# A change to a kernel

A Trainium2 kernel in Tile for eight cores. Each change is traced through the code before it is run; then its result is given, and at the end why.

## The inputs

From the reference program:

~~~python
kernel_name = 'mk_early_fusion_d1_tok_img2048_r4_0b6e7c'
~~~

The reference program's inputs, by name, type and shape, before any split over the cores:

~~~text
x: bfloat16 [8, 256, 64, 2]
txt: bfloat16 [8, 128, 512]
L0_tok_log_dt: bfloat16 [256]
L0_tok_B_ri: bfloat16 [256, 64, 2]
L0_tok_inv_A_real: bfloat16 [256, 64]
L0_tok_A_imag: bfloat16 [256, 64]
L0_attn_Wq: bfloat16 [512, 512]
L0_attn_Wk: bfloat16 [128, 512]
L0_attn_Wv: bfloat16 [128, 512]
L0_attn_Wo: bfloat16 [512, 512]
L0_ffn_gate_w: bfloat16 [64, 512]
L0_ffn_w_gate: bfloat16 [64, 512, 352]
L0_ffn_w_up: bfloat16 [64, 512, 352]
L0_ffn_w_down: bfloat16 [64, 352, 512]
L0_ffn_sw_gate: bfloat16 [512, 704]
L0_ffn_sw_up: bfloat16 [512, 704]
L0_ffn_sw_down: bfloat16 [704, 512]
~~~

## The kernel

This version passes the check below.

~~~python
import numpy as np
import concourse.bass as bass
from concourse import mybir
F32 = mybir.dt.float32
F16 = mybir.dt.float16
BF = mybir.dt.bfloat16
ALU = mybir.AluOpType
ACT = mybir.ActivationFunctionType
AX = mybir.AxisListType
ET = mybir.EngineType
GROUPS = [list(range(8))]
PIECES = (4, 4, 2, 2)
ALL = ("core_a", "core_b", "hbm")
def input_shard_spec():
    return {
        "x": (None, ALL, None, None),
        "txt": (ALL, None, None),
        "L0_tok_log_dt": (ALL,),
        "L0_tok_B_ri": (ALL, None, None),
        "L0_tok_inv_A_real": (ALL, None),
        "L0_tok_A_imag": (ALL, None),
        "L0_ffn_w_gate": (ALL, None, None),
        "L0_ffn_w_up": (ALL, None, None),
        "L0_ffn_w_down": (ALL, None, None),
    }
def _bf16(a):
    import ml_dtypes
    return np.ascontiguousarray(a).astype(ml_dtypes.bfloat16)
def _consts():
    c = {}
    sx = np.zeros((128, 2, 4, 16), np.float32)
    for b in range(4):
        for h in range(32):
            sx[b * 32 + h, h // 16, b, h % 16] = 1
    c["cb"] = _bf16(np.concatenate([np.eye(128), sx.reshape(128, 128), np.tile(np.eye(16), (8, 1))], 1))
    inv = 1.0 / 10000.0 ** (np.arange(0, 32, 2, dtype=np.float32) / 32)
    fr = np.arange(384, dtype=np.float32)[:, None] * inv[None, :].astype(np.float32)
    emb = np.concatenate([fr, fr], -1)
    cos, sin = np.cos(emb).T, np.sin(emb).T.copy()
    sin[:16] *= -1
    c["rope"] = np.concatenate([np.tile(cos, (4, 1)), np.tile(sin, (4, 1))], 1).astype(np.float32)
    s1 = np.tile(np.repeat(np.arange(1, 65), 2), 4)
    off = np.zeros((128, 64), np.float32)
    for r in range(8):
        for r2 in range(r + 1, 8):
            for e in range(8):
                off[r * 8 + e, r2 * 8 + e] = 1
    c["ch"] = np.concatenate([np.eye(128), np.tile(s1, (128, 1)), off], 1).astype(np.float16)
    gx = np.zeros((128, 3, 8, 4, 3), np.float32)
    for t in range(3):
        for r in range(8):
            gx[:, t, r, :, 2] = ((r % 4) * 384 + np.arange(128) * 3 + t)[:, None]
    c["gx"] = gx.reshape(128, 288).astype(np.float16)
    ind = np.zeros((8, 128, 10), np.float32)
    ind[:, :, :8] = np.eye(8)[:, None, :]
    ind[:, 0::2, 8] = 1
    ind[:, 1::2, 9] = 1
    c["ind"] = ind
    return c
def kernel(tc, ins, outs):
    nc = tc.nc
    out = outs[0]
    V, A, P, T, S = nc.vector, nc.scalar, nc.gpsimd, nc.tensor, nc.sync
    C = {k: nc.inline_tensor(v, name="c_" + k) for k, v in _consts().items()}
    x_d = nc.dram_tensor("x_d", [8, 128, 1536], F16)
    base_d = nc.dram_tensor("base_d", [16, 8, 1536], BF)
    a2a_h = nc.dram_tensor("a2a_h", [8, 8, 2, 1024], F16)
    with tc.sbuf_pool(name="sb", bufs=1) as sb, tc.sbuf_pool(name="wk", bufs=2) as wk, \
            tc.manual_schedule(engines={ET.SP, ET.PE, ET.DVE, ET.Activation}):
        ps_cm = tc.psum_pool(name="ps", bufs=1)
        ps = ps_cm.__enter__()
        def mm_ps(dt=F32, shape=(128, 512)):
            return ps.tile(list(shape), dt, name="mm", tag="mm", bufs=1)
        def s_ps(dt=F32, shape=(128, 512)):
            return ps.tile(list(shape), dt, name="sp", tag="sp", bufs=3)
        tp_ps = s_ps
        def warm(dst, n):
            for _ in range(n):
                T.matmul(dst, id16, ch[:, 128:640], start=True, stop=True)
        def big_ps(dt=F32, shape=(128, 2, 512)):
            return ps.tile(list(shape), dt, name="big", tag="big", bufs=2)
        ew_cm = tc.sbuf_pool(name="ew", bufs=1)
        ew = ew_cm.__enter__()
        par = ew.tile([32, 257], BF, name="par")
        S.dma_start(out=par[:, 0:64], in_=ins["L0_tok_inv_A_real"][:, :])
        S.dma_start(out=par[:, 256:257], in_=ins["L0_tok_log_dt"][:].rearrange("(h o) -> h o", o=1))
        S.dma_start(out=par[:, 64:128], in_=ins["L0_tok_A_imag"][:, :])
        S.dma_start(out=par[:, 128:256], in_=ins["L0_tok_B_ri"][:, :, :].rearrange("h n r -> h (n r)"))
        cb = sb.tile([128, 272], BF, name="cb")
        A.dma_start(out=cb[:], in_=C["cb"][:, :])
        idb = cb[:, 0:128]
        sx = cb[:, 128:256].rearrange("p (t f) -> p t f", t=2)
        xin = ew.tile([128, 2, 128], BF, name="xin")
        A.dma_start(out=xin[:], in_=ins["x"][:, :, :, :].rearrange("(t b) h n r -> t (b h) (n r)", t=2).rearrange("t p f -> p t f"))
        txt = sb.tile([128, 512], BF, name="txt")
        S.dma_start(out=txt[:], in_=ins["txt"][:, :, :].rearrange("o p f -> (o p) f"))
        wq = ew.tile([128, 4, 512], BF, name="wq")
        S.dma_start(out=wq[:], in_=ins["L0_attn_Wq"][:, :].rearrange("(c p) h -> p c h", p=128))
        wk_ = ew.tile([128, 512], BF, name="wk_")
        S.dma_start(out=wk_[:], in_=ins["L0_attn_Wk"][:, :])
        ch = sb.tile([128, 704], F16, name="ch")
        S.dma_start(out=ch[:], in_=C["ch"][:, :])
        id16 = ch[:, 0:128]
        iota = ch[:, 128:640].rearrange("p (q s g) -> p q s g", q=4, g=2)
        offm = ch[0:64, 640:704]
        wv = ew.tile([128, 512], BF, name="wv")
        S.dma_start(out=wv[:], in_=ins["L0_attn_Wv"][:, :])
        gw = ew.tile([64, 512], BF, name="gw")
        S.dma_start(out=gw[:], in_=ins["L0_ffn_gate_w"][:, :])
        wo = ew.tile([128, 4, 512], BF, name="wo")
        S.dma_start(out=wo[:], in_=ins["L0_attn_Wo"][:, :].rearrange("(c p) h -> p c h", p=128))
        rope = ew.tile([128, 2, 384], F32, name="rope")
        S.dma_start(out=rope[:], in_=C["rope"][:, :].rearrange("p (t f) -> p t f", t=2))
        pid = S.partition_id()
        ind = sb.tile([128, 10], F32, name="ind")
        S.dma_start(out=ind[:], in_=C["ind"][bass.ds(pid, 1), :, :].rearrange("o p f -> (o p) f"))
        swg = sb.tile([128, 4, 704], BF, name="swg")
        swu = sb.tile([128, 4, 704], BF, name="swu")
        swd = sb.tile([128, 6, 512], BF, name="swd")
        wg = sb.tile([128, 8, 4, 352], BF, name="wg")
        wu = sb.tile([128, 8, 4, 352], BF, name="wu")
        wd = sb.tile([128, 8, 3, 512], BF, name="wd")
        gx = sb.tile([128, 3, 8, 4, 3], F16, name="gx")
        S.dma_start(out=gx[:].rearrange("p a b c d -> p (a b c d)"), in_=C["gx"][:, :])
        mgE = sb.tile([64, 776], F16, name="mgE")
        ones16 = sb.tile([128, 128], F16, name="ones16")
        P.memset(ones16[:], 1.0)
        c1 = sb.tile([64, 8], BF, name="c1")
        P.memset(c1[:], 0.0)
        zero16 = sb.tile([128, 12], F16, name="zero16")
        P.memset(zero16[:], 0.0)
        onesf = sb.tile([64, 384], F16, name="onesf")
        P.memset(onesf[:], 1.0)
        amz = [sb.tile([128, 768], BF, name="amz%d" % i) for i in range(2)]
        for i in range(2):
            P.memset(amz[i][:], 0.0)
        negh = sb.tile([128, 3], F32, name="negh")
        P.memset(negh[:], -0.5)
        sm_cm = tc.sbuf_pool(name="ssm", bufs=1)
        sm_ = sm_cm.__enter__()
        pp = mm_ps()
        for hp in range(2):
            o = slice(64 * hp, 64 * hp + 64)
            sel = sx[0:32, hp, 0:16]
            T.matmul(pp[o, 0:16], par[:, 0:64], sel, start=True, stop=True)
            T.matmul(pp[o, 16:32], par[:, 64:128], sel, start=True, stop=True)
            T.matmul(pp[o, 32:48], par[:, 128:256:2], sel, start=True, stop=True)
            T.matmul(pp[o, 48:64], par[:, 129:256:2], sel, start=True, stop=True)
            T.matmul(pp[o, 64:80], par[:, 256:257].to_broadcast([32, 64]), sel, start=True, stop=True)
        ct = mm_ps()
        for hp in range(2):
            o = slice(64 * hp, 64 * hp + 64)
            for ri in range(2):
                for t in range(2):
                    q = (ri * 2 + t) * 64
                    T.matmul(ct[o, q:q + 64], xin[:, t, ri:128:2], sx[:, hp, :], start=True, stop=True)
        pr = sm_.tile([128, 80], F32, name="pr")
        V.tensor_copy(pr[:], pp[:, 0:80])
        cx = sm_.tile([128, 2, 8, 16], F32, name="cx")
        A.copy(cx[:], ct[:, 0:256].rearrange("p (r b j) -> p r b j", r=2, b=8))
        sm = sm_.tile([128, 16, 16], F32, name="sm")
        (dt_, na, zi, zn, u, zi2, den, inv, z2, k2, er, ei, t0, t1, fr, fi) = [sm[:, i, :] for i in range(16)]
        A.activation(dt_, pr[:, 64:80], ACT.Exp)
        A.activation(na, pr[:, 0:16], ACT.Exp)
        wqT = ew.tile([128, 4, 512], BF, name="wqT")
        wqR = ew.tile([128, 4, 512], BF, name="wqR")
        wkT = ew.tile([128, 4, 128], BF, name="wkT")
        wkR = ew.tile([128, 4, 128], BF, name="wkR")
        wvT = ew.tile([128, 4, 128], BF, name="wvT")
        woT = ew.tile([128, 4, 512], BF, name="woT")
        gwT = sb.tile([128, 4, 64], BF, name="gwT")
        def wtrans(src, np_=128):
            p = s_ps(BF, (128, 4, np_))
            for kc in range(4):
                T.transpose(p[:, kc, :], src[:, kc * 128:(kc + 1) * 128], idb[0:np_, 0:np_])
            return p
        wqv = wqT[:].rearrange("p k (j g d) -> p k j g d", j=4, g=4)
        wqr = wqR[:].rearrange("p k (j g s d) -> p k j g s d", j=4, g=4, s=2)
        for c in range(4):
            p = wtrans(wq[:, c, :])
            A.copy(wqv[:, :, :, c, :], p[:].rearrange("p k (j d) -> p k j d", j=4))
            for h in range(2):
                A.copy(wqr[:, :, :, c, h, :], p[:].rearrange("p k (j s d) -> p k j s d", j=4, s=2)[:, :, :, 1 - h, :])
        p = wtrans(wk_[:])
        A.copy(wkT[:], p[:])
        for h in range(2):
            A.copy(wkR[:].rearrange("p c (g s d) -> p c g s d", g=4, s=2)[:, :, :, h, :],
                   p[:].rearrange("p c (g s d) -> p c g s d", g=4, s=2)[:, :, :, 1 - h, :])
        p = wtrans(wv[:])
        A.copy(wvT[:], p[:])
        p = wtrans(gw[:], 64)
        A.copy(gwT[:], p[:])
        def ln_stats(h):
            st = wk.tile([128, 6], F32, name="lnst", bufs=3)
            mv = wk.tile([128, 2], F32, name="lnmv", bufs=3)
            rs = wk.tile([128, 1], F32, name="lnrs", bufs=3)
            V.bn_stats(st[:], h)
            V.bn_aggr(mv[:], st[:])
            V.tensor_scalar(rs[:], mv[:, 1:2], 1e-5, None, ALU.add)
            P.tensor_tensor(rs[:], rs[:], negh[:, 0:1], ALU.pow)
            return mv, rs
        def ln_apply(dst, h, mv, rs):
            V.tensor_scalar(dst, h, mv[:, 0:1], rs[:], ALU.subtract, ALU.mult)
        def xtrans(xn, dst, i, ti, cp=None):
            p = tp_ps(F16, (128, 4, 128))
            for kc in range(4):
                T.transpose(p[:, kc, :], xn[:, i, kc * 128:(kc + 1) * 128], id16)
            (cp or A.copy)(dst[:, :, ti * 128:(ti + 1) * 128], p[:])
        V.scalar_tensor_tensor(zi, pr[:, 16:32], 0.5, dt_, ALU.mult, ALU.mult)
        V.scalar_tensor_tensor(zn, na, 0.5, dt_, ALU.mult, ALU.mult)
        V.tensor_scalar(u, zn, 1.0, None, ALU.add)
        V.tensor_tensor(zi2, zi, zi, ALU.mult)
        V.tensor_tensor(den, u, u, ALU.mult)
        V.tensor_tensor(den, den, zi2, ALU.add)
        V.reciprocal(inv, den)
        V.tensor_tensor(z2, zn, zn, ALU.mult)
        V.tensor_tensor(z2, z2, zi2, ALU.add)
        V.tensor_scalar(z2, z2, -1.0, 1.0, ALU.mult, ALU.add)
        dd = sm_.tile([128, 9, 2, 16], F32, name="dd")
        V.tensor_tensor(dd[:, 0, 0], z2, inv, ALU.mult)
        V.scalar_tensor_tensor(dd[:, 0, 1], zi, 2.0, inv, ALU.mult, ALU.mult)
        V.scalar_tensor_tensor(k2, dt_, 2.0, inv, ALU.mult, ALU.mult)
        V.tensor_tensor(er, u, k2, ALU.mult)
        V.tensor_tensor(ei, zi, k2, ALU.mult)
        br, bi = pr[:, 32:48], pr[:, 48:64]
        V.tensor_tensor(t0, br, er, ALU.mult)
        V.tensor_tensor(t1, bi, ei, ALU.mult)
        V.tensor_tensor(fr, t0, t1, ALU.subtract)
        V.tensor_tensor(t0, br, ei, ALU.mult)
        V.tensor_tensor(t1, bi, er, ALU.mult)
        V.tensor_tensor(fi, t0, t1, ALU.add)
        sq = sm_.tile([128, 2, 16], F32, name="sq")
        for k in range(8):
            V.tensor_tensor(sq[:], dd[:, k], dd[:, k], ALU.mult)
            V.scalar_tensor_tensor(dd[:, k + 1, 1], dd[:, k, 0], 2.0, dd[:, k, 1], ALU.mult, ALU.mult)
            V.tensor_tensor(dd[:, k + 1, 0], sq[:, 0], sq[:, 1], ALU.subtract)
        W = sm_.tile([128, 2, 16, 32], F32, name="W")
        Wh = sm_.tile([128, 2, 16, 64], F16, name="Wh")
        wt1 = sm_.tile([128, 2, 16, 32], F32, name="wt1")
        wt2 = sm_.tile([128, 2, 16, 32], F32, name="wt2")
        cxt = cx[:].rearrange("p r b j -> p r j b")
        def bc(ap, k, n=2):
            return ap.unsqueeze(1).unsqueeze(3).to_broadcast([128, n, 16, k])
        P.tensor_tensor(wt1[:, :, :, 0:8], cxt, bc(fr, 8), ALU.mult)
        P.tensor_tensor(wt2[:, :, :, 0:8], cxt, bc(fi, 8), ALU.mult)
        P.tensor_tensor(W[:, 0, :, 0:8], wt1[:, 0, :, 0:8], wt2[:, 1, :, 0:8], ALU.subtract)
        P.tensor_tensor(W[:, 1, :, 0:8], wt1[:, 1, :, 0:8], wt2[:, 0, :, 0:8], ALU.add)
        for lv in range(2):
            k = 8 << lv
            P.tensor_tensor(wt1[:, :, :, 0:k], W[:, :, :, 0:k], bc(dd[:, 6 + lv, 0], k), ALU.mult)
            P.tensor_tensor(wt2[:, :, :, 0:k], W[:, :, :, 0:k], bc(dd[:, 6 + lv, 1], k), ALU.mult)
            P.tensor_tensor(W[:, 0, :, k:2 * k], wt1[:, 0, :, 0:k], wt2[:, 1, :, 0:k], ALU.subtract)
            P.tensor_tensor(W[:, 1, :, k:2 * k], wt1[:, 1, :, 0:k], wt2[:, 0, :, 0:k], ALU.add)
        Q = sm_.tile([128, 2, 16, 32], F32, name="Q")
        Qh = sm_.tile([128, 2, 16, 64], F16, name="Qh")
        qt1 = sm_.tile([128, 2, 16, 32], F32, name="qt1")
        qt2 = sm_.tile([128, 2, 16, 32], F32, name="qt2")
        V.memset(Q[:, 0, :, 0:1], 1.0)
        V.memset(Q[:, 1, :, 0:1], 0.0)
        V.tensor_copy(Q[:, :, :, 1:2], dd[:, 0].unsqueeze(3))
        for lv in range(1, 6):
            k = 1 << lv
            V.tensor_tensor(qt1[:, :, :, 0:k], Q[:, :, :, 0:k], bc(dd[:, lv, 0], k), ALU.mult)
            V.tensor_tensor(qt2[:, :, :, 0:k], Q[:, :, :, 0:k], bc(dd[:, lv, 1], k), ALU.mult)
            dst = Q if lv < 5 else Qh
            V.tensor_tensor(dst[:, 0, :, k:2 * k], qt1[:, 0, :, 0:k], qt2[:, 1, :, 0:k], ALU.subtract)
            V.tensor_tensor(dst[:, 1, :, k:2 * k], qt1[:, 1, :, 0:k], qt2[:, 0, :, 0:k], ALU.add)
        A.copy(Qh[:, :, :, 0:32], Q[:])
        A.copy(Wh[:, 0, :, 0:32], W[:, 0])
        A.mul(Wh[:, 1, :, 0:32], W[:, 1], -1.0)
        P.tensor_tensor(wt1[:], W[:], bc(dd[:, 8, 0], 32), ALU.mult)
        wop = ew.tile([128, 4, 4, 4, 32], BF, name="wop")
        P.tensor_copy(wop[:], wo[:].rearrange("p c (g j d) -> p c j g d", g=4, j=4))
        V.tensor_tensor(wt2[:], W[:], bc(dd[:, 8, 1], 32), ALU.mult)
        V.tensor_tensor(Wh[:, 0, :, 32:64], wt1[:, 0], wt2[:, 1], ALU.subtract)
        V.scalar_tensor_tensor(Wh[:, 1, :, 32:64], wt1[:, 1], -1.0, wt2[:, 0], ALU.mult, ALU.subtract)
        Y = sm_.tile([128, 1024], F16, name="Y")
        yps = [[s_ps(), s_ps()], [s_ps(), mm_ps()]]
        for jj in range(2):
            for j in range(8 * jj, 8 * jj + 8):
                for r in range(2):
                    for hp in range(2):
                        o = slice(64 * hp, 64 * hp + 64)
                        dst = yps[jj][hp][o, (j % 8) * 64:(j % 8) * 64 + 64]
                        T.matmul(dst, Wh[o, r, j, :], Qh[o, r, j, :], start=(r == 0), stop=(r == 1))
            V.tensor_copy(Y[0:64, 512 * jj:512 * jj + 512], yps[jj][0][0:64])
            A.copy(Y[64:128, 512 * jj:512 * jj + 512], yps[jj][1][64:128])
        xnt = ew.tile([128, 1, 512], F16, name="xnt")
        mvr = ln_stats(txt[:])
        ln_apply(xnt[:, 0, :], txt[:], *mvr)
        with tc.collective(replica_groups=GROUPS, shared_outs=[a2a_h[:, :, :, :]], sems=1) as cc:
            inc = cc.remote_dma_broadcast_einops(a2a_h[:, :, :, :], Y[:], remote_sem=cc.sems[0],
                                                 rearrange="R (t a S) f -> S a R t f", sizes={"t": 2, "a": 8})
            cc.wait_inc(cc.sems[0], inc, acquire=[a2a_h[:, :, :, :]])
        sm_cm.__exit__(None, None, None)
        att_cm = tc.sbuf_pool(name="att", bufs=1, reuse_waits="tile")
        att = att_cm.__enter__()
        hs = [att.tile([128, 512], F16, name="hs%d" % i) for i in range(2)]
        for i in range(2):
            (S, A)[i].dma_start(out=hs[i][:].rearrange("p (a q) -> p a q", a=8),
                                in_=a2a_h[:, 4 * i:4 * i + 4].rearrange("a r t (j q) -> (r t j) a q", j=16))
        S.dma_start(out=swg[:], in_=ins["L0_ffn_sw_gate"][:, :].rearrange("(c p) i -> p c i", p=128))
        S.dma_start(out=swu[:], in_=ins["L0_ffn_sw_up"][:, :].rearrange("(c p) i -> p c i", p=128))
        S.dma_start(out=swd[:, 0:5, :], in_=ins["L0_ffn_sw_down"][0:640, :].rearrange("(c p) i -> p c i", p=128))
        S.dma_start(out=swd[0:64, 5, :], in_=ins["L0_ffn_sw_down"][640:704, :])
        for e in range(8):
            S.dma_start(out=wg[:, e], in_=ins["L0_ffn_w_gate"][e].rearrange("(c p) i -> p c i", p=128))
            S.dma_start(out=wu[:, e], in_=ins["L0_ffn_w_up"][e].rearrange("(c p) i -> p c i", p=128))
            S.dma_start(out=wd[:, e, 0:2], in_=ins["L0_ffn_w_down"][e, 0:256].rearrange("(c p) i -> p c i", p=128))
            S.dma_start(out=wd[0:96, e, 2], in_=ins["L0_ffn_w_down"][e, 256:352])
        hres = [hs[0][:], hs[1][:], txt[:]]
        xT = att.tile([128, 4, 384], F16, name="xT")
        xtrans(xnt, xT, 0, 2)
        for c in range(4):
            p = s_ps(BF, (128, 4, 128))
            for j in range(4):
                T.transpose(p[:, j, :], wop[:, c, j].rearrange("p g d -> p (g d)"), idb)
            A.copy(woT[:, :, c * 128:(c + 1) * 128], p[:])
        warm(s_ps()[:], 9)
        st2 = [ln_stats(hres[i]) for i in range(2)]
        for i in range(2):
            xns = att.tile([128, 1, 512], F16, name="xns", bufs=2)
            ln_apply(xns[:, 0, :], hres[i], *st2[i])
            xtrans(xns, xT, 0, i, V.tensor_copy if i else A.copy)
        qT = att.tile([128, 4, 384], F16, name="qT")
        kT = att.tile([128, 384], F16, name="kT")
        vv = att.tile([128, 3, 4, 33], F16, name="vv")
        P.memset(vv[:], 1.0)
        nmx = att.tile([128, 4, 3, 4, 32], F16, name="nmx")
        P.memset(nmx[:], 0.0)
        negm = att.tile([128, 4, 384], F16, name="negm")
        oT = att.tile([128, 4, 384], F16, name="oT")
        scale = 32.0 ** -0.5
        def proj_rope(dst, w, wr, parts):
            a = big_ps()
            for kc in range(4):
                T.matmul(a[:, 0, 0:384], w[:, kc, :], xT[:, kc, :], start=(kc == 0), stop=(kc == 3))
            for kc in range(4):
                T.matmul(a[:, 1, 0:384], wr[:, kc, :], xT[:, kc, :], start=(kc == 0), stop=(kc == 3))
            t = att.tile([128, 2, 384], F32, name="rt", bufs=2)
            if parts:
                n = 384 // parts
                for i in range(parts):
                    o = slice(i * n, i * n + n)
                    V.tensor_tensor(t[:, :, o], a[:, :, o], rope[:, :, o], ALU.mult)
                    V.tensor_tensor(dst[:, o], t[:, 0, o], t[:, 1, o], ALU.add)
            else:
                A.copy(t[:], a[:, :, 0:384])
                rope_pool(dst, t)
        def rope_pool(dst, t):
            P.tensor_tensor(t[:], t[:], rope[:], ALU.mult)
            P.tensor_tensor(dst, t[:, 0], t[:, 1], ALU.add)
        def proj_q(j, parts=0):
            proj_rope(qT[:, j, :], wqT[:, :, j * 128:(j + 1) * 128], wqR[:, :, j * 128:(j + 1) * 128], parts)
        halves = {}
        def proj_half(j, h):
            p = mm_ps()
            for kc in range(4):
                T.matmul(p[:, 0:384], (wqT, wqR)[h][:, kc, j * 128:(j + 1) * 128], xT[:, kc, :], start=(kc == 0), stop=(kc == 3))
            if h == 0:
                halves[j] = att.tile([128, 2, 384], F32, name="rt", bufs=2)
            A.copy(halves[j][:, h], p[:, 0:384])
            if h:
                rope_pool(qT[:, j, :], halves[j])
        def proj_v(t):
            p = mm_ps()
            for kc in range(4):
                T.matmul(p[:, 0:128], xT[:, kc, t * 128:(t + 1) * 128], wvT[:, kc, :], start=(kc == 0), stop=(kc == 3))
            A.copy(vv[:, t, :, 0:32], p[:, 0:128].rearrange("p (g d) -> p g d", g=4))
        def s_unit(j, u):
            qt, pr_ = u // 2, u % 2
            for g in (2 * pr_, 2 * pr_ + 1):
                a = s_ps()
                o = slice(32 * g, 32 * g + 32)
                T.matmul(a[:, 0:384], qT[o, j, qt * 128:(qt + 1) * 128], kT[o, :], start=True, stop=True)
                V.tensor_reduce(nmx[:, j, qt, g, 0:1], a[:, 0:384], op=ALU.max, axis=AX.X, negate=True)
        def neg_max(j):
            p = mm_ps(F16, (128, 3, 128))
            for qt in range(3):
                T.transpose(p[:, qt, :], nmx[:, j, qt].rearrange("p g d -> p (g d)"), id16)
            A.copy(negm[:, j, :], p[:].rearrange("p a b -> p (a b)"))
        def e_unit(j, u):
            kt, pr_ = u // 2, 1 - u % 2
            a = big_ps()
            if (j, u) in fill:
                for f in fill[j, u]:
                    f()
            else:
                warm(a[:, 0, :], 1)
            for gg in range(2):
                o = slice(32 * (2 * pr_ + gg), 32 * (2 * pr_ + gg) + 32)
                T.matmul(a[:, gg, 0:384], kT[o, kt * 128:(kt + 1) * 128], qT[o, j, :], start=True, stop=False)
            for gg in range(2):
                o = slice(32 * (2 * pr_ + gg), 32 * (2 * pr_ + gg) + 32)
                T.matmul(a[:, gg, 0:384], ones16[o, :], negm[o, j, :], start=False, stop=True)
            pt = att.tile([128, 2, 384], F16, name="pt", bufs=12)
            A.activation(pt[:], a[:, :, 0:384], ACT.Exp, scale=scale)
            return (kt, pr_), pt
        def av_mm(dst, j, qt):
            for g in range(4):
                for kt in range(3):
                    T.matmul(dst[:, g, :], pts[j][kt, g // 2][:, g % 2, qt * 128:(qt + 1) * 128], vv[:, kt, g, :],
                             start=(kt == 0), stop=(kt == 2))
        def att_av(j):
            acc = mm_ps(F32, (128, 3, 4, 33))
            for qt in range(3):
                av_mm(acc[:, qt], j, qt)
            rc = att.tile([128, 3, 4, 1], F32, name="rc", bufs=2)
            V.reciprocal(rc[:], acc[:, :, :, 32:33])
            on = att.tile([128, 3, 4, 32], F16, name="on", bufs=2)
            V.tensor_tensor(on[:], acc[:, :, :, 0:32], rc[:].to_broadcast([128, 3, 4, 32]), ALU.mult)
            return on
        def att_o(j, on):
            p = mm_ps(F16, (128, 3, 128))
            for qt in range(3):
                T.transpose(p[:, qt, :], on[:, qt].rearrange("p g d -> p (g d)"), id16)
            A.copy(oT[:, j, :], p[:].rearrange("p a b -> p (a b)"))
        proj_rope(kT, wkT[:], wkR[:], 1)
        proj_q(0, 3)
        s0 = [lambda: proj_q(1), lambda: proj_v(0), lambda: proj_v(1), lambda: proj_v(2), lambda: proj_half(2, 0), lambda: None]
        for u in range(6):
            s_unit(0, u)
            s0[u]()
        s_unit(1, 0)
        neg_max(0)
        s_unit(1, 1)
        s_todo = [(j, u) for j in range(1, 4) for u in range(6)][2:]
        pts, on = [{} for _ in range(4)], [None] * 4
        hp_ = [None] * 3
        def wo_res(t):
            hp_[t] = s_ps()
            T.matmul(hp_[t][:], id16 if t < 2 else idb, hres[t], start=True, stop=False)
        def wo_part(j, t, ot=None):
            T.matmul(hp_[t][:], oT[:, j, t * 128:(t + 1) * 128] if ot is None else ot, woT[:, j, :],
                     start=False, stop=(ot is not None))
        wl = [lambda t=t: wo_res(t) for t in range(3)] + [lambda j=j, t=t: wo_part(j, t) for j in range(2) for t in range(3)]
        fill = {(0, 0): [lambda: proj_half(2, 1)], (0, 2): [lambda: proj_half(3, 0)], (0, 3): [lambda: proj_half(3, 1)],
                (2, 5): wl[0:1], (3, 0): wl[1:3], (3, 1): wl[3:5], (3, 2): wl[5:6], (3, 3): wl[6:7], (3, 4): wl[7:8],
                (3, 5): wl[8:9]}
        for j in range(4):
            for u in range(6):
                key, pt = e_unit(j, u)
                pts[j][key] = pt
                if u == 5 and j < 3:
                    neg_max(j + 1)
                if s_todo:
                    s_unit(*s_todo.pop(0))
                if j and u == 1:
                    on[j - 1] = att_av(j - 1)
                if j and u == 3:
                    att_o(j - 1, on[j - 1])
        for t in range(3):
            wo_part(2, t)
        acc = [mm_ps(F32, (128, 4, 33))[:], big_ps()[:, 0, 0:132].rearrange("p (g d) -> p g d", g=4),
               big_ps()[:, 0, 0:132].rearrange("p (g d) -> p g d", g=4)]
        on3 = []
        def av_qt(t):
            av_mm(acc[t], 3, t)
            rc = att.tile([128, 4, 1], F32, name="rc3", bufs=3)
            V.reciprocal(rc[:], acc[t][:, :, 32:33])
            o = att.tile([128, 4, 32], F16, name="on3", bufs=3)
            V.tensor_tensor(o[:], acc[t][:, :, 0:32], rc[:].to_broadcast([128, 4, 32]), ALU.mult)
            on3.append(o)
        def o_qt(t):
            p = mm_ps(F16, (128, 128))
            T.transpose(p[:], on3[t][:].rearrange("p g d -> p (g d)"), id16)
            ot = att.tile([128, 128], F16, name="oT3", bufs=3)
            (V.tensor_copy if t == 2 else A.copy)(ot[:], p[:])
            return ot
        av_qt(0)
        av_qt(1)
        ot = [o_qt(0)]
        av_qt(2)
        wo_part(3, 0, ot[0][:])
        for t in range(1, 3):
            ot.append(o_qt(t))
            wo_part(3, t, ot[t][:])
        warm(big_ps()[:, 0, :], 8)
        xn2 = sb.tile([128, 3, 512], F16, name="xn2")
        h2 = sb.tile([128, 3, 512], F32, name="h2")
        junk = att.tile([128, 512], F16, name="junk", bufs=2)
        s12 = wk.tile([128, 4], F32, name="s12", bufs=1)
        def ln2_nb(mv, rs):
            nb = wk.tile([128, 1], F32, name="lnnb", bufs=3)
            V.scalar_tensor_tensor(nb[:], mv[:, 0:1], -1.0, rs[:], ALU.mult, ALU.mult)
            return nb
        def ln2_act(t, rs, nb):
            A.activation(xn2[:, t, :], hp_[t][:], ACT.Identity, bias=nb[:], scale=rs[:])
        mv0, rs0 = ln_stats(hp_[0][:])
        A.activation(junk[:], hp_[1][:], ACT.Identity, accum_out=s12[:, 0:1])
        A.activation(junk[:], hp_[1][:], ACT.Square, accum_out=s12[:, 1:2])
        mv2, rs2 = ln_stats(hp_[2][:])
        nb0 = ln2_nb(mv0, rs0)
        ln2_act(0, rs0, nb0)
        V.tensor_scalar(s12[:, 0:2], s12[:, 0:2], 1.0 / 512, None, ALU.mult)
        V.tensor_tensor(s12[:, 2:3], s12[:, 0:1], s12[:, 0:1], ALU.mult)
        V.scalar_tensor_tensor(s12[:, 2:3], s12[:, 1:2], 1e-5, s12[:, 2:3], ALU.add, ALU.subtract)
        P.tensor_tensor(s12[:, 3:4], s12[:, 2:3], negh[:, 0:1], ALU.pow)
        nb2 = ln2_nb(mv2, rs2)
        ln2_act(2, rs2, nb2)
        V.tensor_scalar(xn2[:, 1, :], hp_[1][:], s12[:, 0:1], s12[:, 3:4], ALU.subtract, ALU.mult)
        att_cm.__exit__(None, None, None)
        ew_cm.__exit__(None, None, None)
        late_cm = tc.sbuf_pool(name="late", bufs=1, reuse_waits="tile")
        late = late_cm.__enter__()
        xT2 = late.tile([128, 4, 384], F16, name="xT2")
        def x_send(i):
            o = slice(64 * i, 64 * i + 64)
            with tc.collective(replica_groups=GROUPS, shared_outs=[x_d[:, o, :]], sems=1, stream="x%d" % i) as cc:
                inc = cc.remote_dma_broadcast_einops(x_d[:, o, :], xn2[o].rearrange("p t f -> p (t f)"), remote_sem=cc.sems[0],
                                                     repeat="R p f -> S R p f")
                cc.wait_inc(cc.sems[0], inc, acquire=[x_d[:, o, :]])
        mx8 = late.tile([128, 3, 8], F32, name="mx8")
        nm0 = late.tile([128, 3], F32, name="nm0")
        ssum = late.tile([128, 3], F32, name="ssum")
        mg = late.tile([128, 3, 2, 64], F16, name="mg")
        ex = late.tile([128, 3, 64], F32, name="ex")
        lgp = [None] * 3
        def one_bank(t, w):
            return mm_ps(F32, (128, w))[:] if t == 2 else big_ps()[:, 0, 0:w]
        def xt2(t):
            p = one_bank(t, 256).bitcast(F16).rearrange("p (k f) -> p k f", k=4)
            for kc in range(4):
                T.transpose(p[:, kc, :], xn2[:, t, kc * 128:(kc + 1) * 128], id16)
            V.tensor_copy(xT2[:, :, t * 128:(t + 1) * 128], p)
        def logits(t):
            lgp[t] = one_bank(t, 64)
            for kc in range(4):
                T.matmul(lgp[t], xT2[:, kc, t * 128:(t + 1) * 128], gwT[:, kc, :], start=(kc == 0), stop=(kc == 3))
        def row_max(t):
            V.max(mx8[:, t, :], lgp[t])
            V.tensor_scalar(nm0[:, t:t + 1], mx8[:, t, 0:1], -1.0, None, ALU.mult)
            A.activation(ex[:, t, :], lgp[t], ACT.Exp, bias=nm0[:, t:t + 1], accum_out=ssum[:, t:t + 1])
        def top_mask(t):
            V.tensor_scalar(mg[:, t, 0, :], lgp[t], mx8[:, t, 5:6], None, ALU.is_ge)
        xt2(0)
        logits(0)
        xt2(2)
        logits(2)
        xt2(1)
        logits(1)
        x_send(0)
        row_max(0)
        row_max(2)
        top_mask(0)
        row_max(1)
        top_mask(2)
        top_mask(1)
        for t in range(3):
            A.copy(h2[:, t, :], hp_[t][:])
        V.reciprocal(ssum[:], ssum[:])
        for t in range(3):
            V.scalar_tensor_tensor(mg[:, t, 1, :], ex[:, t, :], ssum[:, t:t + 1], mg[:, t, 0, :], ALU.mult, ALU.mult)
        aS = late.tile([128, 6, 384], BF, name="aS")
        base = late.tile([128, 1536], BF, name="base")
        ball = late.tile([128, 6144], BF, name="ball")
        cA = late.tile([64, 8, 8], BF, name="cA")
        silu = {}
        def shared_half(it, w):
            n = 128 if it < 5 else 64
            a = mm_ps()[:]
            for kc in range(4):
                T.matmul(a[0:n, 0:384], (swg, swu)[w][:, kc, it * 128:it * 128 + n], xT2[:, kc, :],
                         start=(kc == 0), stop=(kc == 3))
            if w == 0:
                sg = late.tile([128, 384], F32, name="sg", bufs=3)
                A.activation(sg[0:n], a[0:n, 0:384], ACT.Silu)
                silu[it] = [n, None, sg]
            else:
                silu[it][1] = a
        def shared_up(it):
            shared_half(it, 0)
            shared_half(it, 1)
            shared_mul(it)
        def shared_mul(it):
            n, a, sg = silu[it]
            V.tensor_tensor(aS[0:n, it, :], a[0:n, 0:384], sg[0:n], ALU.mult)
        def shared_down(t):
            p = mm_ps()
            for it in range(6):
                n = 128 if it < 5 else 64
                T.matmul(p[:], aS[0:n, it, t * 128:(t + 1) * 128], swd[0:n, it, :], start=(it == 0), stop=(it == 5))
            V.tensor_tensor(base[:, t * 512:(t + 1) * 512], p[:], h2[:, t, :], ALU.add)
        mgT = late.tile([64, 776], F16, name="mgT")
        inc_ = late.tile([64, 384], F32, name="inc_")
        mgp = [s_ps(F16, (64, 384)) for i in range(2)]
        for t in range(3):
            T.transpose(mgp[0][:, t * 128:(t + 1) * 128], mg[:, t, 0, :], id16)
        V.tensor_tensor_scan(inc_[:], onesf[:], mgp[0][:], 0.0, ALU.mult, ALU.add)
        shared_half(0, 0)
        for t in range(3):
            T.transpose(mgp[1][:, t * 128:(t + 1) * 128], mg[:, t, 1, :], id16)
        A.copy(mgT[:, 384:768], mgp[1][:])
        V.tensor_tensor(mgT[:, 0:384], inc_[:], mgp[0][:], ALU.mult)
        V.tensor_copy(mgT[:, 768:776], inc_[:, 376:384])
        with tc.collective(replica_groups=GROUPS, shared_outs=[mgE[:]], sems=1, stream="m") as cc:
            inc = cc.remote_dma_broadcast_einops(mgE[:], mgT[:], remote_sem=cc.sems[0],
                                                 rearrange="R (S e) f -> S (R e) f", sizes={"e": 8})
            cc.wait_inc(cc.sems[0], inc, acquire=[mgE[:]])
        x_send(1)
        ps_cm.__exit__(None, None, None)
        pl_cm = tc.psum_pool(name="pl", bufs=1, reuse_waits="tile")
        pl = pl_cm.__enter__()
        def mm_ps(dt=F32, shape=(128, 512)):
            return pl.tile(list(shape), dt, name="mml", tag="mml", bufs=8)
        shared_half(0, 1)
        V.tensor_scalar(c1[:, 0:1], inc_[:, 383:384], 64.0, None, ALU.min)
        shared_mul(0)
        shared_up(1)
        shared_up(2)
        tot = mgE[:, 775:776]
        op = mm_ps()
        T.matmul(op[0:64, 0:1], offm, tot, start=True, stop=True)
        offs = late.tile([64, 1], F32, name="offs")
        V.tensor_copy(offs[:], op[0:64, 0:1])
        pv = late.tile([64, 384], F16, name="pv")
        V.tensor_scalar(pv[:], mgE[:, 0:384], 0.0, offs[:], ALU.is_gt, ALU.mult)
        V.tensor_tensor(pv[:], pv[:], mgE[:, 0:384], ALU.add)
        shared_half(3, 0)
        pvp = mm_ps(F16, (128, 2, 3, 64))
        for t in range(3):
            T.transpose(pvp[:, 0, t, :], pv[:, t * 128:(t + 1) * 128], id16[0:64, 0:64])
            T.transpose(pvp[:, 1, t, :], mgE[:, 384 + t * 128:384 + (t + 1) * 128], id16[0:64, 0:64])
        pvT = late.tile([128, 3, 64], F16, name="pvT")
        V.tensor_copy(pvT[:], pvp[:, 0])
        A.copy(gx[:, :, :, :, 0:2].rearrange("p t r q g -> p (t r q) g"), pvp[:, 1].rearrange("p t (x g) -> p (t x) g", g=2))
        shared_half(3, 1)
        def send_base():
            with tc.collective(replica_groups=GROUPS, shared_outs=[base_d[:, :, :], cA[:]], sems=1, stream="b") as cc:
                inc = cc.remote_dma_broadcast_einops(base_d[:, :, :], base[:], remote_sem=cc.sems[0],
                                                     rearrange="R (S p) f -> S p R f", sizes={"p": 16})
                inc += cc.remote_dma_broadcast_einops(cA[:], c1[:], remote_sem=cc.sems[0], repeat="R p f -> S p R f")
                cc.wait_inc(cc.sems[0], inc, acquire=[base_d[:, :, :], cA[:]])
            with tc.collective(replica_groups=GROUPS, shared_outs=[ball[:]], sems=1, stream="c") as cc:
                inc = cc.remote_dma_broadcast_einops(ball[:], base_d[:, 4:8, :].rearrange("p r f -> p (r f)"), remote_sem=cc.sems[0],
                                                     repeat="R p f -> S (R p) f")
                cc.wait_inc(cc.sems[0], inc, acquire=[ball[:]])
            for i in range(2):
                S.dma_start(out=out[4 + 2 * i:6 + 2 * i].rearrange("b s f -> (b s) f").rearrange("(t p) f -> p t f", p=128),
                            in_=ball[:, 3072 * i:3072 * i + 3072].rearrange("p (t f) -> p t f", t=6))
        def moe(hf):
            selT = late.tile([128, 12, 4, 128], F16, name="selT", tag="selT")
            gp = mm_ps(F32, (128, 12))[:]
            T.matmul(gp, id16, zero16[:], start=True, stop=False)
            sa = late.tile([128, 12, 512], F16, name="sel", tag="sel")
            sel = [sa[:, tt] for tt in range(12)]
            for tt in range(12):
                r, t = 4 * hf + tt // 3, tt % 3
                V.tensor_tensor(sel[tt].rearrange("p (q s g) -> p q s g", q=4, g=2), pvT[:, t, r * 8:r * 8 + 8].rearrange("p (q g) -> p q g", g=2).unsqueeze(2)
                                .to_broadcast([128, 4, 64, 2]), iota, ALU.is_equal)
                for q in range(4):
                    T.matmul(gp[:, 3 * q:3 * q + 3], sel[tt][:, q * 128:(q + 1) * 128], gx[:, t, r, q, :],
                             start=False, stop=(tt == 11 and q == 3))
                if hf == 0 and tt in (0, 3, 6, 9):
                    shared_half(4 + tt // 6, tt % 6 // 3)
            ix = late.tile([128, 4], mybir.dt.uint32, name="ix", tag="ix")
            V.tensor_scalar(ix[:], gp[:, 2:12:3], 1536.0 * hf, None, ALU.add)
            xg = [late.tile([128, 512], F16, name="xg", tag="xg", bufs=4) for _ in range(4)]
            for q in range(4):
                P.indirect_dma_start(xg[q][:], None, x_d[:, :, :].rearrange("r p (t f) -> (r p t) f", t=3),
                                     bass.IndirectOffsetOnAxis(ix[:, q:q + 1], 0))
            gs = late.tile([128, 4], F32, name="gs", tag="gs")
            gs0 = late.tile([128, 4], F32, name="gs0", tag="gs0")
            V.tensor_scalar(gs0[:], gp[:, 0:12:3], ind[:, 8:9], None, ALU.mult)
            V.scalar_tensor_tensor(gs[:], gp[:, 1:12:3], ind[:, 9:10], gs0[:], ALU.mult, ALU.add)
            if hf == 0:
                for it in range(3, 6):
                    shared_mul(it)
            def sel_t(tt):
                p = mm_ps(F16, (128, 4, 128))
                for q in range(4):
                    T.transpose(p[:, q, :], sel[tt][:, q * 128:(q + 1) * 128], id16)
                (V.tensor_copy if tt % 2 else A.copy)(selT[:, tt], p[:])
            for tt in range(12):
                sel_t(tt)
            if hf == 0:
                shared_down(0)
                shared_down(1)
            XT = [late.tile([128, 4, 128], F16, name="XT", tag="XT", bufs=4) for _ in range(4)]
            for q in range(4):
                p = mm_ps(F16, (128, 4, 128))
                for kc in range(4):
                    T.transpose(p[:, kc, :], xg[q][:, kc * 128:(kc + 1) * 128], id16)
                (V.tensor_copy if q % 2 else A.copy)(XT[q][:].rearrange("p k (g s) -> p k g s", g=2),
                                                     p[:].rearrange("p k (s g) -> p k g s", g=2))
            ysb = late.tile([128, 4, 512], F16, name="ysb", tag="ysb")
            ams = {}
            def exp_up(q):
                gu = [mm_ps()[:], mm_ps()[:]]
                for w, ww in enumerate((wg, wu)):
                    for it in range(3):
                        n = 128 if it < 2 else 96
                        for ee in range(2):
                            e = 2 * q + ee
                            d = gu[w][0:n, (it * 2 + ee) * 64:(it * 2 + ee) * 64 + 64]
                            for kc in range(4):
                                T.matmul(d, ww[:, e, kc, it * 128:it * 128 + n], XT[q][:, kc, ee * 64:ee * 64 + 64],
                                         start=(kc == 0), stop=(kc == 3))
                sg = late.tile([128, 384], F32, name="sgm", tag="sgm", bufs=2)
                am = amz[q % 2]
                ad = am[:].rearrange("p (i g f) -> p i g f", i=3, g=2)
                ad = [ad[:, :, g, g:128:2] for g in range(2)]
                A.activation(sg[:, 0:256], gu[0][:, 0:256], ACT.Silu)
                A.activation(sg[0:96, 256:384], gu[0][0:96, 256:384], ACT.Silu)
                for g in range(2):
                    V.tensor_tensor(ad[g][:, 0:2], gu[1][:, 0:256].rearrange("p (i g f) -> p i g f", i=2, g=2)[:, :, g],
                                    sg[:, 0:256].rearrange("p (i g f) -> p i g f", i=2, g=2)[:, :, g], ALU.mult)
                    V.tensor_tensor(ad[g][0:96, 2], gu[1][0:96, 256 + 64 * g:320 + 64 * g], sg[0:96, 256 + 64 * g:320 + 64 * g], ALU.mult)
                ams[q] = am
            def exp_down(q):
                yp = mm_ps()
                for it in range(3):
                    n = 128 if it < 2 else 96
                    for ee in range(2):
                        T.matmul(yp[:], ams[q][0:n, (it * 2 + ee) * 128:(it * 2 + ee + 1) * 128], wd[0:n, 2 * q + ee, it, :],
                                 start=(it + ee == 0), stop=(it + ee == 3))
                A.activation(ysb[:, q, :], yp[:], ACT.Copy, scale=gs[:, q:q + 1])
            for q in range(4):
                exp_up(q)
                if hf == 0 and q == 0:
                    shared_down(2)
                    send_base()
                if q:
                    exp_down(q - 1)
            exp_down(3)
            first = [sum(PIECES[:h]) for h in range(5)]
            rr = {}
            ev = late.tile([128, 12, 512], BF, name="every", tag="sel")
            def combine(h):
                part = late.tile([128, 4, 512], BF, name="part", tag="part", bufs=2)
                for i in range(first[h], first[h + 1]):
                    p = mm_ps()
                    for q in range(4):
                        T.matmul(p[:], selT[:, i, q, :], ysb[:, q, :], start=(q == 0), stop=(q == 3))
                    V.scalar_tensor_tensor(part[:, i - first[h], :], base[:, (i % 3) * 512:(i % 3 + 1) * 512],
                                           ind[:, 4 * hf + i // 3:4 * hf + i // 3 + 1], p[:], ALU.mult, ALU.add)
                rr[h] = late.tile([128, 512 * PIECES[h]], BF, name="rr", tag="rr%d" % h)
                with tc.collective(replica_groups=GROUPS, shared_outs=[rr[h][:]], sems=1, stream="r%d" % h) as cc:
                    inc = cc.remote_dma_broadcast_einops(rr[h][:], part[:, 0:PIECES[h]].rearrange("p t f -> p (t f)"), remote_sem=cc.sems[0],
                                                         rearrange="R (S p) f -> S (R p) f", sizes={"p": 16})
                    cc.wait_inc(cc.sems[0], inc, acquire=[rr[h][:]])
            def gather(h):
                n = PIECES[h]
                red = late.tile([16, 4, 512], BF, name="red", tag="red", bufs=2)
                for t in range(n):
                    p = mm_ps()
                    T.matmul(p[0:16], cb[:, 256:272], rr[h][:, t * 512:t * 512 + 512], start=True, stop=True)
                    (V.tensor_copy if t % 2 else A.copy)(red[:, t, :], p[0:16])
                every = ev[:, first[h]:first[h] + n]
                with tc.collective(replica_groups=GROUPS, shared_outs=[every], sems=1, stream="g%d" % h) as cc:
                    inc = cc.remote_dma_broadcast_einops(every.rearrange("p t f -> p (t f)"), red[:, 0:n].rearrange("p t f -> p (t f)"),
                                                         remote_sem=cc.sems[0], repeat="R p f -> S (R p) f")
                    cc.wait_inc(cc.sems[0], inc, acquire=[every])
                rows = out[:, :, :].rearrange("b s f -> (b s) f")[(12 * hf + first[h]) * 128:(12 * hf + first[h + 1]) * 128]
                S.dma_start(out=rows.rearrange("(t p) f -> p t f", p=128), in_=every)
            combine(0)
            combine(1)
            gather(0)
            combine(2)
            gather(1)
            combine(3)
            gather(2)
            gather(3)
        moe(0)
        few = late.tile([64, 2], F32, name="few")
        fwh = late.tile([64, 1], F16, name="fwh")
        V.tensor_reduce(few[:, 0:1], cA[:, 0:4, 0], op=ALU.add, axis=AX.X)
        V.tensor_scalar(fwh[:], few[:, 0:1], 64.0, None, ALU.is_lt)
        fp = mm_ps()
        T.matmul(fp[0:1, 0:1], fwh[:], ones16[0:64, 0:1], start=True, stop=True)
        flag = late.tile([1, 1], mybir.dt.int32, name="flag")
        V.tensor_copy(flag[:], fp[0:1, 0:1])
        fv = nc.values_load(flag[0:1, 0:1], min_val=0, max_val=64)
        with tc.If(fv > 0):
            moe(1)
        pl_cm.__exit__(None, None, None)
        late_cm.__exit__(None, None, None)
~~~

## The check

Each version is built for the chip and then run in the instruction-level simulator with its race detector on. The run must end, and the outputs must be finite and agree with the reference within bounds. A version can fail by a data race, a semaphore race, a deadlock, NaN or inf, wrong values, a read of memory that it has not written, or a refusal by the build. The simulator fills memory that was never written with NaN and refuses most reads of bytes that still belong to an earlier tile. Tile gives a tile its slot at its first write; tiles of one tag take their slots in the order in which the code first writes them, while other ready work may be reordered; a deadlock over slots is found when the kernel is built.

## Change 1, to the kernel above

~~~diff
--- before.py
+++ after.py
@@ -522,7 +522,7 @@
             p = one_bank(t, 256).bitcast(F16).rearrange("p (k f) -> p k f", k=4)
             for kc in range(4):
                 T.transpose(p[:, kc, :], xn2[:, t, kc * 128:(kc + 1) * 128], id16)
-            V.tensor_copy(xT2[:, :, t * 128:(t + 1) * 128], p)
+            (V.tensor_copy if t else A.copy)(xT2[:, :, t * 128:(t + 1) * 128], p)
         def logits(t):
             lgp[t] = one_bank(t, 64)
             for kc in range(4):
@@ -533,11 +533,12 @@
             A.activation(ex[:, t, :], lgp[t], ACT.Exp, bias=nm0[:, t:t + 1], accum_out=ssum[:, t:t + 1])
         def top_mask(t):
             V.tensor_scalar(mg[:, t, 0, :], lgp[t], mx8[:, t, 5:6], None, ALU.is_ge)
+        wt = s_ps()[:]
         xt2(0)
+        xt2(2)
         logits(0)
-        xt2(2)
+        xt2(1)
         logits(2)
-        xt2(1)
         logits(1)
         x_send(0)
         row_max(0)
@@ -563,7 +564,7 @@
                 T.matmul(a[0:n, 0:384], (swg, swu)[w][:, kc, it * 128:it * 128 + n], xT2[:, kc, :],
                          start=(kc == 0), stop=(kc == 3))
             if w == 0:
-                sg = late.tile([128, 384], F32, name="sg", bufs=3)
+                sg = late.tile([128, 384], F32, name="sg", bufs=4)
                 A.activation(sg[0:n], a[0:n, 0:384], ACT.Silu)
                 silu[it] = [n, None, sg]
             else:
@@ -587,27 +588,27 @@
         for t in range(3):
             T.transpose(mgp[0][:, t * 128:(t + 1) * 128], mg[:, t, 0, :], id16)
         V.tensor_tensor_scan(inc_[:], onesf[:], mgp[0][:], 0.0, ALU.mult, ALU.add)
-        shared_half(0, 0)
         for t in range(3):
             T.transpose(mgp[1][:, t * 128:(t + 1) * 128], mg[:, t, 1, :], id16)
         A.copy(mgT[:, 384:768], mgp[1][:])
         V.tensor_tensor(mgT[:, 0:384], inc_[:], mgp[0][:], ALU.mult)
         V.tensor_copy(mgT[:, 768:776], inc_[:, 376:384])
-        with tc.collective(replica_groups=GROUPS, shared_outs=[mgE[:]], sems=1, stream="m") as cc:
-            inc = cc.remote_dma_broadcast_einops(mgE[:], mgT[:], remote_sem=cc.sems[0],
-                                                 rearrange="R (S e) f -> S (R e) f", sizes={"e": 8})
-            cc.wait_inc(cc.sems[0], inc, acquire=[mgE[:]])
-        x_send(1)
+        with tc.manual_schedule(engines={ET.Pool}):
+            with tc.collective(replica_groups=GROUPS, shared_outs=[mgE[:]], sems=1, stream="m") as cc:
+                inc = cc.remote_dma_broadcast_einops(mgE[:], mgT[:], remote_sem=cc.sems[0],
+                                                     rearrange="R (S e) f -> S (R e) f", sizes={"e": 8})
+                cc.wait_inc(cc.sems[0], inc, acquire=[mgE[:]])
+            x_send(1)
         ps_cm.__exit__(None, None, None)
         pl_cm = tc.psum_pool(name="pl", bufs=1, reuse_waits="tile")
         pl = pl_cm.__enter__()
         def mm_ps(dt=F32, shape=(128, 512)):
             return pl.tile(list(shape), dt, name="mml", tag="mml", bufs=8)
+        V.tensor_scalar(c1[:, 0:1], inc_[:, 383:384], 64.0, None, ALU.min)
+        shared_half(0, 0)
         shared_half(0, 1)
-        V.tensor_scalar(c1[:, 0:1], inc_[:, 383:384], 64.0, None, ALU.min)
         shared_mul(0)
-        shared_up(1)
-        shared_up(2)
+        shared_half(1, 0)
         tot = mgE[:, 775:776]
         op = mm_ps()
         T.matmul(op[0:64, 0:1], offm, tot, start=True, stop=True)
@@ -616,7 +617,8 @@
         pv = late.tile([64, 384], F16, name="pv")
         V.tensor_scalar(pv[:], mgE[:, 0:384], 0.0, offs[:], ALU.is_gt, ALU.mult)
         V.tensor_tensor(pv[:], pv[:], mgE[:, 0:384], ALU.add)
-        shared_half(3, 0)
+        shared_half(1, 1)
+        shared_mul(1)
         pvp = mm_ps(F16, (128, 2, 3, 64))
         for t in range(3):
             T.transpose(pvp[:, 0, t, :], pv[:, t * 128:(t + 1) * 128], id16[0:64, 0:64])
@@ -624,7 +626,7 @@
         pvT = late.tile([128, 3, 64], F16, name="pvT")
         V.tensor_copy(pvT[:], pvp[:, 0])
         A.copy(gx[:, :, :, :, 0:2].rearrange("p t r q g -> p (t r q) g"), pvp[:, 1].rearrange("p t (x g) -> p (t x) g", g=2))
-        shared_half(3, 1)
+        shared_half(2, 0)
         def send_base():
             with tc.collective(replica_groups=GROUPS, shared_outs=[base_d[:, :, :], cA[:]], sems=1, stream="b") as cc:
                 inc = cc.remote_dma_broadcast_einops(base_d[:, :, :], base[:], remote_sem=cc.sems[0],
@@ -652,7 +654,7 @@
                     T.matmul(gp[:, 3 * q:3 * q + 3], sel[tt][:, q * 128:(q + 1) * 128], gx[:, t, r, q, :],
                              start=False, stop=(tt == 11 and q == 3))
                 if hf == 0 and tt in (0, 3, 6, 9):
-                    shared_half(4 + tt // 6, tt % 6 // 3)
+                    shared_half((5 + tt // 3) // 2, (5 + tt // 3) % 2)
             ix = late.tile([128, 4], mybir.dt.uint32, name="ix", tag="ix")
             V.tensor_scalar(ix[:], gp[:, 2:12:3], 1536.0 * hf, None, ALU.add)
             xg = [late.tile([128, 512], F16, name="xg", tag="xg", bufs=4) for _ in range(4)]
@@ -664,8 +666,13 @@
             V.tensor_scalar(gs0[:], gp[:, 0:12:3], ind[:, 8:9], None, ALU.mult)
             V.scalar_tensor_tensor(gs[:], gp[:, 1:12:3], ind[:, 9:10], gs0[:], ALU.mult, ALU.add)
             if hf == 0:
-                for it in range(3, 6):
-                    shared_mul(it)
+                shared_mul(2)
+                shared_mul(3)
+                shared_half(4, 1)
+                shared_half(5, 0)
+                shared_half(5, 1)
+                shared_mul(4)
+                shared_mul(5)
             def sel_t(tt):
                 p = mm_ps(F16, (128, 4, 128))
                 for q in range(4):
~~~

### Trace

1. The diff, in order.
 - `xt2`: the copy of t=0 moves from DVE to ACT (PSUM F16 to `xT2`).
 - `wt = s_ps()[:]` is new (tag "sp"). The xt2/logits order becomes xt2(0), xt2(2), logits(0), xt2(1), logits(2), logits(1) (tags "big" and "mm").
 - `sg` goes from 3 to 4 buffers.
 - `shared_half(0, 0)` moves from pool `ps` to after the opening of `pl`.
 - The "m" collective and `x_send(1)` are wrapped in `tc.manual_schedule(engines={ET.Pool})`.
 - The `c1` write comes earlier. The halves and muls of `it` 1 to 5 are re-spread, with a new index formula in moe(0), and `shared_up` loses its calls.

2. ACT copy in xt2. ACT may read PSUM at any dtype (the Trainium skill's PSUM page), and the destination is SBUF F16. Columns 0:128 of `xT2` are written by ACT, 256:384 and 128:256 by DVE: disjoint. The ACT queue holds `ln2_act(0)` and `ln2_act(2)` before it, and their inputs come from DVE work that does not depend on xT2. The writer engine of these `late` bytes changes, but it is an ordinary Tile write into a pool with `reuse_waits="tile"`, so the earlier att/ew accessors are tracked per tile. Legal and ordered.

3. Can the new order deadlock on slots? Big has 2 slots, first written in order: xt2(0), lgp0, xt2(1), lgp1. Mm has 1: xt2(2), then lgp2.
 - xt2(0) takes A; lgp0 takes B.
 - xt2(1) needs A, freed by the ACT copy, whose only input is the xt2(0) transposes already ahead on PE.
 - logits(2) needs the mm slot, freed by DVE's xt2(2) copy. It also reads that copy.
 - logits(1) needs either A (DVE's xt2(1) copy) or B (readers `row_max(0)` and `top_mask(0)`).
 In the harder case, B, DVE runs row_max(0), row_max(2), top_mask(0) before row_max(1). Row_max(2) needs lgp2, which PE issues before logits(1). ACT's exps go 0, 2, 1. Nothing ahead of top_mask(0) needs lgp1, so PE is released and no cycle forms.

4. Does `wt` hold a fourth sp slot while `hp_[0..2]` occupy all three? It is never written or read: `wt` does not occur again. A slot is given at first write, so `wt` takes none, and the two `mgp` tiles then wait only for the `hp_` tiles, freed after the `A.copy(h2...)` lines and `ln2` reads. Those ACT copies precede the `mgp` users and need nothing from PE after logits(1). What the builder does with an untouched tile is not printed; nothing in the lines makes it a user of memory.

5. Space: `sg` grows by 384*4 = 1536 B per partition. Sum of live pools, padded to 32 B.
 - sb: cb 544, txt 1024, ch 1408, ind 64, swg 5632, swu 5632, swd 6144, wg 22528, wu 22528, wd 24576, gx 576, mgE 1568, ones16 256, c1 32, zero16 32, onesf 768, amz 3072, negh 32, gwT 512, xn2 3072, h2 6144 = 106144.
 - wk: 96*4 + 32 = 416.
 - late: xT2 3072, mx8/nm0/ssum 160, mg 768, ex 768, aS 4608, base 3072, ball 12288, cA 128, sg 6144, mgT 1568, inc_ 1536, offs 32, pv 768, pvT 384, selT 12288, sel 12288, ix 32, xg 4096, gs/gs0 64, XT 4096, ysb 4096, sgm 3072, part 8192, rr 12288, red 8192, few/fwh/flag 96 = 104096.
 Total 210656 B. The Trainium skill's SBUF page gives about 208 KiB usable, which leaves about 2,200 B. It fits, though narrowly.

6. `shared_half(0, 0)` in the new pool. `mm_ps` is looked up when called, and after the redefinition it is the `mml` version with 8 slots. ps held 1+3+2*2 = 8 banks, and pl holds 8 with per-tile reuse waits. The new tiles wait for `lgp`, `mgp` and `hp_` readers, all emitted earlier on DVE/ACT and not dependent on pl matmuls. The "m" payload in `mgT` no longer waits behind this half.

7. The mul and half sequence. Formula: tt=0 gives 5, (2,1); tt=3 gives 6, (3,0); tt=6 gives 7, (3,1); tt=9 gives 8, (4,0). Outside: (0,0),(0,1),(1,0),(1,1),(2,0) before moe; (4,1),(5,0),(5,1) after the `gs` line. Each of the 12 pairs appears once and w=0 precedes w=1, so `silu[it]` exists when used. Mul(0) and mul(1) are before moe; mul(2), mul(3), mul(4), mul(5) all follow their halves and precede `shared_down(0)`. Every aS row read there is written.

8. Slots of mml, in the order of first writes: h00, h01, h10, op, h11, pvp, h20 and gp take the eight; h21, h30, h31, h40, h41, h50, h51, sel_t0 and sel_t1 reuse freed ones. In the written order mul(1) comes before h41, and the gp readers `ix`, `gs0`, `gs` and mul(2) come before sel_t0 and sel_t1, so a slot can come free for each. DVE reaches mul(4) and mul(5) with h41 and h51 already ahead on PE. For sg, it=4 takes slot 0 (freed by mul(0)) and it=5 slot 1 (freed by mul(1)). No cycle, and gp's accumulation stays alone in its bank.

9. Around mgE: PE runs h10, op (waits for mgE), h11, pvp (waits for `pv`). DVE runs mul(0), offs, pv, mul(1), then pvT. Mul(1) needs h11, which PE issues before pvp. Closes. The `c1` write reads `inc_`, produced by the scan earlier on DVE; the memset precedes it and `send_base` follows.

10. Pool block. Does holding Pool order make a cross-core wait? Pool sends "m", then x_send(1). "m" on each core depends on `mgT` from local logits and not on any core's x_send(1), so all "m" sends can go out. The semaphores are per collective, with streams "m" and "x1" as before. The indirect gather still reads `x_d` after both acquires. Nested handling of `manual_schedule` is not printed; the body contains only the two collectives, so losing the outer set there would reorder nothing on PE, DVE or ACT that matters.

11. Weighing: no read precedes its write, and no slot cycle appears. The riskiest access is logits(1) reusing the lgp0 bank, closed by `top_mask(0)` and `row_max(0)` lying before `row_max(1)` on DVE. The leftover doubts are the margin of about 2,200 B and the nested schedule scope. The forecast is a pass.

Verdict before the run: it passes the check (chance of passing: 83 in 100).

### Result

The version passed the check.

## Why change 1 passed

A near version deadlocked:

~~~text
concourse.bass_interp.DeadlockException: Deadlock detected!
Tile sp_1263 (needed by I-1270, InstMatmult from kernel.py::79) is waiting for a slot of tag 'sp' (without tag= or offset=, a tile's tag is its name) of pool 'ps' (bufs=3); all of that tag's slots are held by sp_1032, sp_1046, sp_1048.
If the tiles on a line above must be live at the same time, raise bufs= for their tag or give some of them another tag.
Core 0, ins I-1271, InstMatmult from kernel.py::79 deadlocked waiting for instruction I-1270, InstMatmult from kernel.py::79 to start in instruction I-1271
[cut]
~~~

From that version to this one:

~~~diff
--- before.py
+++ after.py
@@ -536,13 +536,9 @@
         wt = s_ps()[:]
         xt2(0)
-        warm(wt, 2)
         xt2(2)
         logits(0)
-        warm(wt, 2)
         xt2(1)
         logits(2)
-        warm(wt, 2)
         logits(1)
-        warm(wt, 3)
         x_send(0)
         row_max(0)
~~~

Tag "sp" has `bufs=3`, and after `wo_res` its three slots hold `hp_[0]` to `hp_[2]`. Their last readers are the `A.copy(h2[:, t, :], hp_[t][:])` lines. `manual_schedule` covers PE and Activation, so those copies stand behind the Exps of `row_max` on ACT, and each Exp needs logits from PE.

The change adds a fourth sp tile, `wt = s_ps()[:]`, but nothing writes it. The check's rule is that a slot is given at the first write, so `wt` takes none, and the `mgp` tiles get slots once the copies are done.

The near version put `warm(wt, 2)` between `xt2(0)` and `xt2(2)`. That first write needs a slot while PE still has `xt2(2)` and all logits behind it. The chain closes: warm waits for `h2`, `h2` for the Exps, the Exps for logits, logits for warm. The message names sp_1263 waiting on tag 'sp', held by sp_1032, sp_1046 and sp_1048 (by the order of the code the `hp_` tiles, the last three sp tiles written before `wt`), and I-1271 behind I-1270. Removing the four `warm` lines breaks it.

The reordered `xt2`/`logits` slots form no cycle either: "big" is freed by the ACT copy of `xt2(0)`, then by DVE's `xt2(1)` copy or the lgp0 readers. The twelve shared halves are each called once.

On a chip. No chip run of this version is shown, and a pass in the simulator leaves that open.

The trace in hindsight. The forecast was right. Step 4 decided it: `wt` is never written, so the three sp slots stay with `hp_`. Its doubt about an untouched tile, and step 10's about the nested `manual_schedule`, which rested on unprinted builder behaviour, are settled only as far as that both build and run in the simulator. The space total in step 5 recounts to 106144 + 416 + 104096 = 210656, margin about 2,200, and the pass fits it.

One false statement: step 2 says of the two `ln2_act` that "their inputs come from DVE work"; `rs` is finished by `P.tensor_tensor(..., ALU.pow)` on Pool and `hp_` is written by PE. The conclusion stands, since none of it depends on `xT2`. Step 11 ranked `logits(1)` as riskiest; the near run puts sp slots closer to failure.

To carry over. When a change adds a tile to a tag whose slots are all held, find its first write: if that write stands on an in-order engine ahead of work that the holders' last readers need, it deadlocks, and if no write exists it takes no slot.
